# A change to a kernel

A Trainium2 kernel in raw Bass. Each change is traced through the code before it is run; then its result is given, and at the end why.

## The inputs

The reference program's inputs, by name, type and shape:

~~~text
x: float32 [4, 256, 256]
ctx_512: float32 [4, 256, 64]
L0_attn_cos: float32 [512, 16]
L0_attn_sin: float32 [512, 16]
L0_attn_Wq: float32 [256, 256]
L0_attn_Wk: float32 [256, 256]
L0_attn_Wv: float32 [256, 256]
L0_attn_Wo: float32 [256, 256]
L0_xattn_W0: float32 [8, 64, 32]
L0_xattn_a_self0: float32 [8, 32]
L0_xattn_a_neigh0: float32 [8, 32]
L0_xattn_b0: float32 [8, 32]
L0_xattn_W1: float32 [8, 256, 32]
L0_xattn_a_self1: float32 [8, 32]
L0_xattn_a_neigh1: float32 [8, 32]
L0_xattn_b1: float32 [8, 32]
L0_ffn_w1: float32 [682, 256]
L0_ffn_w3: float32 [682, 256]
L0_ffn_w2: float32 [256, 682]
L1_attn_Wq: float32 [256, 256]
L1_attn_Wk: float32 [256, 256]
L1_attn_Wv: float32 [256, 256]
L1_attn_Wo: float32 [256, 256]
L1_xattn_Wq: float32 [2048, 256]
L1_xattn_w_kc_q: float32 [16, 128, 192]
L1_xattn_w_kc_kv: float32 [16, 128, 64]
L1_xattn_W_qr: float32 [16, 192, 64]
L1_xattn_W_kr: float32 [16, 64, 64]
L1_xattn_Wo: float32 [256, 2048]
L1_ffn_gate_kernel: float32 [256, 8]
L1_ffn_wi_0: float32 [8, 256, 256]
L1_ffn_wi_1: float32 [8, 256, 256]
L1_ffn_wo: float32 [8, 256, 256]
~~~

## The kernel

This version passes the check below. Parts that the changes do not touch are left out, as marked.

~~~python
from contextlib import ExitStack
import numpy as np
import concourse.bass as bass
from concourse import mybir
F32 = mybir.dt.float32
F32R = mybir.dt.float32r
BF16 = mybir.dt.bfloat16
U32 = mybir.dt.uint32
ALU = mybir.AluOpType
ACT = mybir.ActivationFunctionType
AX = mybir.AxisListType
P = 128
B, S, D = 4, 256, 256
NPAIR = 2
TILES = B * S // P
TPP = TILES // NPAIR
PT = TPP * P
CTX = 64
GH, GO = 8, 32
HID = 682
HC = 6
HP = HC * P
AH, AD = 16, 16
MH, MK, MCQ, MR = 16, 128, 192, 64
QCH = MCQ // 2
NE = 8
# ... lines 27 to 32 stand in the diff
                  wd_qkv, wd_o, m_q, m_kcq, m_qr, m_kr, m_kckv, m_o, gate_w, moe, c_ident, c_block,
                  c_tri, c_rope, c_mrope, c_sel, c_iota, out):
    ctx = ExitStack()
    with ctx:
        def sb(name, shape, dt=F32):
            return ctx.enter_context(nc.sbuf_tensor(name, shape, dt))
        def sem(name):
            return ctx.enter_context(nc.semaphore(name))
        def over(*regions):
# ... lines 42 to 46 left out
        def carve(region, at, *dims, rows=P):
# ... lines 48 to 51 left out
            elif len(dims) == 3:
# ... lines 53 to 66 left out
        block_mask = sb("block_mask", [P, P + GH])
        rope = sb("rope", [P, 2, 2, 2, AD])
        mrope = sb("mrope", [P, 2, 2, CTX])
        sel_r = sb("sel_r", [TR, GH, P], F32R)
# ... lines 71 to 75 left out
        GF = GH * GO + GH
        GW = GF + TR
# ... lines 78 to 89 left out
        MW = sb("MW", [P, 6144])
        mq, mkcq = carve(MW, 0, 8, D), carve(MW, 2048, 2, 8, P, rows=QCH)
        mqr, mkr = carve(MW, 4096, 8, MCQ, rows=MR), carve(MW, 5632, 8, MR, rows=MR)
        raw = [carve(MW, a, b) for a, b in ((0, 2 * HP), (2 * HP, 2 * HP), (4 * HP, HC * D))]
        mkckv, mo = carve(MW, 0, MH, CTX), carve(MW, 1024, MH, D)
        WC = sb("WC", [P, 2, MH * CTX])
        WE = sb("WE", [P, MH // 2, D])
        sel = WE[0:TR, 0:4, :].rearrange("p a (b n) -> p (a b) n", b=2)
# ... lines 98 to 102 left out
        NV = P + GH
# ... lines 104 to 116 left out
        ft = [carve(A1, 1024 * i, TPP, D) for i in range(2)]
        mask = [carve(A1, 2048 + 1024 * i, TPP, D) for i in range(2)]
        sneg = [carve(A1, 4096 + 32 * i, TPP, GH) for i in range(2)]
# ... lines 120 to 123 left out
        trow = [carve(R1, 512 * i, PT, rows=TR) for i in range(2)]
# ... lines 125 to 134 left out
        nmax_d = sb("nmax_d", [P, 4, 2])
        gm, silu_m = carve(A1, 0, 4, PT), carve(A1, 2048, 2, PT)
        logits, top8, top_i = carve(A1, 3072, TILES, NE), carve(A1, 3136, TILES, 8), carve(A1, 3200, TILES, 8)
        top_f = carve(A1, 3264, TILES, 8)
        gap, w_first, w_second = carve(A1, 3328, TILES), carve(A1, 3336, TILES), carve(A1, 3344, TILES)
        pick1, pick2 = carve(A1, 3352, TILES, NE), carve(A1, 3416, TILES, NE)
        combine = carve(A1, 3480, TILES, NE)
        rec_d = sb("rec_d", [P, D])
        fold_g, fold_b = carve(A0, 0, 2, 512, rows=QCH), carve(A0, 1024, 512)
# ... lines 144 to 150 stand in the diff
        consts_ready, casts_ready = sem("consts"), sem("casts")
        pool_link, dve_link = sem("pool_link"), sem("dve_link")
        y_ready, r_done, stats_ready, rstd_ready = sem("y_ready"), sem("r_done"), sem("stats"), sem("rstd_s")
        x_ready, xt_ps, xt_ready, xl_ready = sem("x_ready"), sem("xt_ps"), sem("xt_ready"), sem("xl_ready")
        q_ps, kv_ps, f_min, f_exp, f_done, v_done = (sem("a_" + n) for n in "q_ps kv_ps min exp feat v".split())
        kva_ps, kvm_done, nd_ps, a_tok_done, at_ps, at_done = (sem("a_" + n) for n in "kva_ps kvm nd_ps tok at_ps at".split())
        wg_done, ft_ps, ft_done, tr_ps, tr_done, trow_done, tb_ps = (
            sem("b_" + n) for n in "wg ft_ps ft tr_ps tr trow tb".split())
        b_tc, b_a2, b_lr, b_e, b_exp, b_rec, b_norm = (sem("b_" + n) for n in "tc a2 lr e exp rec norm".split())
        b_pt, b_evd, b_eva, b_av, b_m, b_em, b_h = (sem("b_" + n) for n in "pt evd eva av m em h".split())
        sum_ps, sums_done, abs_done, quant = (sem("c_" + n) for n in "sum_ps sums abs quant".split())
        h1_ps, c_silu, c_g, c_hi, c_lo = (sem("c_" + n) for n in "h_ps silu g hi lo".split())
        d_zero = sem("d_zero")
        qkv_ps, d_rope, d_v, rp_ps, d_qkt = (sem("d_" + n) for n in "qkv_ps rope v rp_ps qkt".split())
        d_t1, d_s, d_max, d_exp, d_pt, d_evd, d_eva, d_av, d_fin = (
            sem("d_" + n) for n in "t1 s max exp pt evd eva av fin".split())
        fo_g, fo_gs, fo_b, fo_bs, fo_c, fo_cs, fo_e, fo_es = (
            sem("fo_" + n) for n in "g gs b bs c cs e es".split())
        kvr_done, kvt_ps, kvt_done, qc_ps, qc_done = (sem("e_" + n) for n in "kvr kvt_ps kvt qc_ps qc".split())
        e_s, e_max, e_exp, e_norm, e_pt, e_evd, e_eva, e_av, e_ctx = (
            sem("e_" + n) for n in "s max exp norm pt evd eva av ctx".split())
        lg_ps, gap_done, gap_ready, gap_exp = (sem("f_" + n) for n in "lg_ps lg gap gap_exp".split())
        m_h, m_silu, m_g, m_y, m_acc = (sem("m_" + n) for n in "h silu g y acc".split())
# ... lines 174 to 179 left out
        def _(sp):
            def load(dst, src, what):
                sp.dma_start(dst, src).then_inc(ld[what], 16)
            load(XT[:, :, 0:PT], x_t[:, :, 0:PT], "xt0")
            load(WA[:, 0:2048], wa, "wa")
            load(XT[:, :, PT:2 * PT], x_t[:, :, PT:2 * PT], "xt1")
            load(block_mask[:], c_block, "block")
            load(ident[:], c_ident, "ident")
            load(X[:], x, "x")
            for src, dst, what in zip((ffn1, ffn3, ffn2), raw, ("ffn1", "ffn3", "ffn2")):
                load(dst, src, what)
            load(wg0[:, 0:GH * GO], gat_w0, "wg0")
            load(CT[:], ctx_t, "ctxt")
            load(a_bc, gat_a.partition_broadcast(P), "ga")
            load(wg1[:, :, 0:GH * GO], gat_w1, "wg1")
            load(sel[:], c_sel, "sel")
            load(gbias[:], gat_b, "gb")
            load(tri[:], c_tri, "tri")
            load(rope[:], c_rope, "rope")
            load(mrope[:], c_mrope, "mrope")
            load(KVR[:, :, 0, :], ctx_rows, "ctxr")
# ... lines 201 to 218 stand in the diff
            sp.wait_ge(fo_e, 4)
            for e in range(NE):
                if e >= 4:
                    sp.wait_ge(m_y, 2 * 2 * (e - 3))
                sp.dma_start(MW[:, (e % 4) * 1536:(e % 4 + 1) * 1536], moe[:, e, :]).then_inc(slot_ld[e % 4], 16)
            for p in range(NPAIR):
                sp.wait_ge(x_ready, 5 * TILES + TPP * (p + 1))
                sp.dma_start(out[:, TPP * p:TPP * (p + 1), :], X[:, TPP * p:TPP * (p + 1), :]).then_inc(stored, 16)
            sp.wait_ge(stored, 16 * NPAIR)
        @block.tensor
        def _(pe):
            freed = [()] * 8
            def claim(b, *freed_by):
                for s_, v_ in freed[b]:
                    pe.wait_ge(s_, v_)
                freed[b] = freed_by
                return bank[b]
            def transpose(dst, src):
                return pe.transpose(dst, src, ident[:])
            def norm_transposes(L, p):
                pe.wait_ge(x_ready, L * TILES + TPP * (p + 1))
                for c in range(2):
                    n = (2 * (L - 1) + p) * 2 + c
                    ps = claim(6 + c, (xl_ready, n + 1) if L == 1 else (xt_ready, n + 1))
# ... lines 243 to 245 left out
            def project_out(L, p, banks, lhs, rhs, chunks):
                for tt in range(TPP):
                    n = L * TILES + TPP * p + tt
                    if tt % 2 == 0:
                        ps = claim(banks[tt // 2], (r_done, n + 2))
# ... lines 251 to 254 left out
            def project_in(p):
                pe.wait_ge(ld[f"xt{p}"], 16)
                if p == 0:
                    pe.wait_ge(ld["wa"], 16)
                for oc in range(2):
                    ps = claim(oc, (f_done, 6 * p + oc + 1))
# ... lines 261 to 264 left out
                for tt in range(TPP):
                    ps = claim(2 + tt, (f_done, 6 * p + tt + 3), (v_done, TPP * p + tt + 1))
# ... lines 267 to 270 left out
            def linear_attention(p):
                for j in range(2):
                    ps = claim(6 + j, (kvm_done, 2 * p + j + 1))
# ... lines 274 to 281 left out
                for tt in range(TPP):
                    ps = claim(tt, (a_tok_done, TPP * p + tt + 1))
# ... lines 284 to 286 left out
                        last = pe.matmul(ps[:, c * NV:(c + 1) * NV], qf[p][:, c, tt * P:(tt + 1) * P],
                                         kvm[:, tt // 2, c, :], start=True, stop=True)
                    last.then_inc(nd_ps, 1)
            def linear_out(p):
                ps = [claim(4 + c, (at_done, 2 * p + c + 1)) for c in range(2)]
                for tt in range(TPP):
                    pe.wait_ge(a_tok_done, TPP * p + tt + 1)
                    for c in range(2):
                        last = transpose(ps[c][:, tt * P:(tt + 1) * P], a_tok[:, tt % 2, c * P:(c + 1) * P])
# ... lines 296 to 304 stand in the diff
                    pe.wait_ge(b_h, 4 * p + 4)
                    pe.wait_ge(wg_done, 2)
                nch = 1 if l == 0 else 2
                def weights(c, a, b):
# ... lines 309 to 321 stand in the diff
                last.then_inc(tr_ps, 1)
            def neighbour_rows(hh):
                lp, h = hh // GH, hh % GH
                if h == 0:
                    pe.wait_ge(trow_done, lp + 1)
                ps = claim(h % 2, (b_tc, hh + 1))
                pe.matmul(ps[:], sel_r[:, h, :], trow[lp % 2], start=True, stop=True).then_inc(tb_ps, 1)
            def gat_turn(n):
                pe.wait_ge(b_norm, n + 1)
                ps = claim(2 + n % 2, moved(b_evd, b_eva, n))
# ... lines 332 to 336 left out
            def gat_mix(n):
                lp, i = n // 16, n % 16
                h, j = i // 2, i % 2
                b_ = 4 + 2 * (h // 4) + j
                if h % 4 == 0:
                    claim(b_, (b_m, 4 * lp + 2 * (h // 4) + j + 1))
                wait_moved(pe, b_evd, b_eva, n)
                q = 32 * (h % 4)
                for mt in range(2):
                    last = pe.matmul(bank[b_][q:q + GO, 0:S], ft[lp % 2][:, 2 * j + mt, h * GO:(h + 1) * GO],
                                     ptb[:, n % 2, mt * S:(mt + 1) * S], start=(mt == 0), stop=(mt == 1))
                last.then_inc(b_av, 1)
            def gat_out(p):
                pe.wait_ge(b_h, 8 + 4 * p + 4)
                for tt in range(TPP):
                    n = TILES + TPP * p + tt
                    if tt % 2 == 0:
                        ps = claim(6 + tt // 2, (r_done, n + 2))
                    for c in range(2):
                        last = transpose(ps[:, (tt % 2) * D + c * P:(tt % 2) * D + (c + 1) * P],
# ... lines 357 to 363 stand in the diff
                for k in range(GN + 6):
                    if k % 2 == 0 and 2 <= k // 2 + 1 < GN // 2:
                        neighbour_rows(k // 2 + 1)
                    if 3 <= k < GN + 3:
# ... lines 368 to 378 stand in the diff
                pe.wait_ge(abs_done, 3)
                ps = claim(5, (sums_done, 1))
                pe.matmul(ps[:, 0:3], ones[:], abs_sum[:], start=True, stop=True).then_inc(sum_ps, 1)
            def stage_c(p):
                pe.wait_ge(quant, 3)
                pe.wait_ge(xl_ready, 2 * (p + 1))
                for k in range(HC):
                    n = HC * p + k
                    for part, w in enumerate((w1t, w3t)):
                        ps = claim(2 * part + n % 2, (c_g, n + 1))
# ... lines 389 to 392 left out
                    norm_transposes(1, 1)
                    turn_context()
                for tt in range(TPP):
                    n = 2 * TILES + TPP * p + tt
                    if tt % 2 == 0:
                        ps = claim(4 + tt // 2, (r_done, n + 2))
                    for i, (k, g_) in enumerate((k, g_) for k in range(HC) for g_ in (hg_lo, hg_hi)):
                        if tt == 0:
                            pe.wait_ge(c_lo, HC * p + k + 1)
# ... lines 402 to 435 stand in the diff
                    ps = claim(q, (fo_es, q + 1))
                    for h in range(4 * q, 4 * q + 4):
                        last = pe.matmul(ps[64 * (h % 2):64 * (h % 2) + 64, (h // 2 % 2) * D:(h // 2 % 2 + 1) * D],
                                         mkckv[:, h, :], mo[:, h, :], start=True, stop=True)
                    last.then_inc(fo_e, 1)
            def stage_d(p):
                pe.wait_ge(ld["wd"], 32)
                pe.wait_ge(casts_ready, 1)
                pe.wait_ge(xt_ready, 4 + 2 * (p + 1))
                for tt in range(TPP):
                    n = TPP * p + tt
                    t = (TPP * p + tt) * P
                    ps, ps2 = claim(n % 2, (d_t1, n + 1)), claim(2 + n % 2, (d_v, n + 1))
# ... lines 449 to 459 left out
                def scores(i):
                    n, j, h = 32 * p + i, i // AH, i % AH
                    ps = claim(i % 3, (d_exp, n + 1))
# ... lines 463 to 470 left out
                def turn(i):
                    n = 32 * p + i
                    pe.wait_ge(d_exp, n + 1)
                    ps = claim(3 + i % 2, moved(d_evd, d_eva, n))
# ... lines 475 to 477 left out
                def mix(i):
                    n, j, h = 32 * p + i, i // AH, i % AH
                    g = 8 * p + 4 * j + h // 4
                    b_ = 5 + g % 2
                    if h % 4 == 0:
                        claim(b_, (d_fin, g + 1))
                    wait_moved(pe, d_evd, d_eva, n)
                    q = 32 * (h % 4)
                    for part in range(2):
                        for kt in range(2):
                            w = vp[:, 2 * j + kt, h * 32:(h + 1) * 32] if part == 0 else ones[:, 0:32]
                            last = pe.matmul(bank[b_][q:q + 32, part * S + kt * P:(part + 1) * S], w,
# ... lines 490 to 501 left out
            def turn_heads(p, tt):
                n = TPP * p + tt
                pe.wait_ge(d_rope, n + 1)
                for half in range(2):
                    ps = claim(4 + half, (d_qkt, 2 * n + half + 1))
# ... lines 507 to 509 left out
            def turn_context():
                pe.wait_ge(kvr_done, 1)
                for p in range(NPAIR):
                    ps = claim(6 + p, (kvt_done, p + 1))
# ... lines 514 to 517 left out
            def stage_e(p):
                pe.wait_ge(xt_ready, 8 + 2 * (p + 1))
                pe.wait_ge(fo_cs, 4)
                for m in range(8):
                    ps = claim(m % 4, (qc_done, 8 * p + m + 1))
                    for c in range(2):
                        last = pe.matmul(ps[:], WC[:, c, m * P:(m + 1) * P], XT[:, c, p * PT:(p + 1) * PT],
# ... lines 525 to 528 left out
                def scores(i):
                    n, j, h = 32 * p + i, i // MH, i % MH
                    ps = claim(i % 3, (e_exp, n + 1))
# ... lines 532 to 536 left out
                def turn(i):
                    n = 32 * p + i
                    pe.wait_ge(e_norm, n + 1)
                    ps = claim(3 + i % 2, moved(e_evd, e_eva, n))
# ... lines 541 to 545 left out
                def mix(i):
                    n, j, h = 32 * p + i, i // MH, i % MH
                    g = 8 * p + 4 * j + h // 4
                    b_ = 5 + g % 2
                    if h % 4 == 0:
                        claim(b_, (e_ctx, g + 1))
                    wait_moved(pe, e_evd, e_eva, n)
                    q = 64 * (h % 2)
                    for lt in range(2):
                        last = pe.matmul(bank[b_][q:q + 64, (h // 2 % 2) * S:(h // 2 % 2 + 1) * S],
# ... lines 556 to 568 left out
            def gate(p):
                pe.wait_ge(xt_ready, 12 + 2 * (p + 1))
                pe.wait_ge(ld["gate"], 16)
                ps = claim(4, (gap_done, p + 1))
# ... lines 573 to 578 left out
            def expert_in(e, p):
                pe.wait_ge(slot_ld[e % 4], 16 * (e // 4 + 1))
                slot = (e % 4) * 1536
                for mc in range(2):
                    n = (2 * e + p) * 2 + mc
                    for part in range(2):
                        w = carve(MW, slot + 512 * part, 2, D)
                        ps = claim(2 * part + n % 2, (m_g, n + 1))
# ... lines 587 to 590 left out
            def expert_out(e, p):
                g = 2 * e + p
                pe.wait_ge(m_g, 2 * g + 2)
                w = carve(MW, (e % 4) * 1536 + 1024, 2, D)
                for tp in range(2):
                    ps = claim(4 + 2 * (g % 2) + tp, (m_acc, TPP * g + 2 * tp + 2))
# ... lines 597 to 606 left out
            pe.wait_ge(ld["ident"], 16)
# ... lines 608 to 625 left out
            gate(0)
            expert_in(0, 0)
            norm_transposes(4, 1)
            gate(1)
# ... lines 630 to 635 left out
        def _(act):
            def copy(dst, src, scale=1.0):
                return act.activation(dst, src, ACT.Copy, scale=scale)
            def norm_moves(L, p):
                for c in range(2):
                    n = (2 * (L - 1) + p) * 2 + c
                    act.wait_ge(xt_ps, n + 1)
                    if L == 1:
                        copy(xh[p][:, c, :], bank[6 + c][:]).then_inc(xt_ready, 1)
                        continue
                    copy(XT[:, c, p * PT:(p + 1) * PT], bank[6 + c][:]).then_inc(xt_ready, 1)
            def stage_a(p):
                for i in range(6):
                    n = 6 * p + i
                    if i < TPP:
                        act.wait_ge(kv_ps, TPP * p + i + 1)
                        copy(vo[p][:, i, :, 0:P], bank[2 + i][:, D:2 * D].rearrange("p (c n) -> p c n", c=2))\
                            .then_inc(v_done, 1)
                    act.wait_ge(f_min, n + 1)
                    w = 512 if i < 2 else D
                    act.activation(fmin[:, n % 3, 0:w], fmin[:, n % 3, 0:w], ACT.Exp).then_inc(f_exp, 1)
            def linear_out(p):
# ... lines 658 to 674 stand in the diff
                    act.wait_ge(b_a2, 2 * hh - 2)
# ... lines 676 to 682 stand in the diff
                        neighbour_rows(k // 2 + 1)
                    if 1 <= k <= GN:
                        n = k - 1
                        act.wait_ge(b_e, n + 1)
                        if n >= 3:
                            act.wait_ge(b_pt, n - 2)
                        if n >= 4:
                            act.wait_ge(b_norm, n - 3)
                        for s in range(2):
                            last = act.activation(pb[:, n % 3, s * S:(s + 1) * S], eb[:, n % 2, s * S:(s + 1) * S],
                                                  ACT.Exp, bias=nmax_b[:, n % 4, s:s + 1], scale=-1.0,
                                                  accum_out=sum_b[:, n % 4, s:s + 1])
                        last.then_inc(b_exp, 1)
                    n = k - 4
                    if 0 <= n < GN and n % 2:
                        act.wait_ge(b_pt, n + 1)
# ... lines 699 to 724 stand in the diff
                    copy(WE[:, 2 * q:2 * q + 2, :], bank[q][:].rearrange("p (a n) -> p a n", a=2)).then_inc(fo_es, 1)
            def stage_c(p):
                if p:
                    act.wait_ge(y_ready, 2 * TILES + TPP)
                for k in range(HC + 1):
                    n = HC * p + k
                    if k < HC:
                        act.wait_ge(h1_ps, n + 1)
                        if n >= 2:
# ... lines 734 to 736 left out
                    if k:
                        act.wait_ge(c_g, n)
                        copy(hg_hi[:, k - 1, :], hg[:, (n - 1) % 2, :]).then_inc(c_hi, 1)
            def turn_context():
                for p in range(NPAIR):
                    act.wait_ge(kvt_ps, p + 1)
                    copy(KVT[:, p * PT:(p + 1) * PT], bank[6 + p][:]).then_inc(kvt_done, 1)
            def stage_d(p):
                if p == 0:
                    act.wait_ge(d_zero, 1)
                def move_heads(tt):
                    for half in range(2):
                        n = 2 * (TPP * p + tt) + half
                        act.wait_ge(rp_ps, n + 1)
                        copy(qkt[:, 4 * half:4 * half + 4, tt * P:(tt + 1) * P],
                             bank[4 + half][:].rearrange("p (c n) -> p c n", c=4)).then_inc(d_qkt, 1)
                for tt in range(TPP):
                    n = TPP * p + tt
                    act.wait_ge(qkv_ps, n + 1)
                    copy(vp[:, tt, :].rearrange("p (h i) -> p h i", h=AH)[:, :, 0:AD],
# ... lines 757 to 760 left out
                for k in range(34):
# ... lines 762 to 772 left out
                    if i >= 0 and i % 2:
# ... lines 774 to 777 left out
                        copy(ptd[:, i % 2, :], bank[3 + i % 2][:, 0:384]).then_inc(d_eva, 1)
            def stage_e(p):
                for m in range(8):
                    act.wait_ge(qc_ps, 8 * p + m + 1)
                    copy(qc[:, m, :], bank[m % 4][:]).then_inc(qc_done, 1)
                for k in range(37):
# ... lines 784 to 794 left out
                    if 0 <= i < 32 and i % 2:
# ... lines 796 to 799 left out
                        copy(pte[:, i % 2, :], bank[3 + i % 2][:]).then_inc(e_eva, 1)
                    i = k - 5
                    if i >= 0 and i % 4 == 3:
                        n, q = 32 * p + i, i // 4
                        act.wait_ge(e_av, n + 1)
                        copy(ctx_lat_t[:, 2 * (q % 4):2 * (q % 4) + 2, (q // 4) * S:(q // 4 + 1) * S],
                             bank[5 + q % 2][:].rearrange("p (a n) -> p a n", a=2)).then_inc(e_ctx, 1)
            def gate(p):
# ... lines 808 to 837 left out
            gate(0)
            expert_in(0, 0)
            norm_moves(4, 1)
            gate(1)
# ... lines 842 to 844 left out
        def _(dve):
# ... lines 846 to 850 left out
            def gat_weights():
                dve.wait_ge(ld["ga"], 16)
                dve.wait_ge(ld["wg0"], 16)
                dve.wait_ge(ld["wg1"], 16)
                for step, (w, rows, first) in enumerate(((wg0[:, :], CTX, 0), (wg1[:, 0, :], P, 2), (wg1[:, 1, :], P, 2))):
                    for k in range(2):
                        t = prod_tmp[0:rows, :]
                        link(dve.tensor_tensor(t, w[:, 0:GH * GO], a_bc[0:rows, first + k, :], ALU.mult))
                        for o in (GH * GO,) if k == 0 else (GF, GF + 32):
                            last = dve.tensor_reduce(w[:, o:o + GH], t.rearrange("p (h o) -> p h o", h=GH), AX.X, ALU.add)
                        link(last)
                    if rows == CTX or step == 2:
                        dve.sem_inc(wg_done, 1)
            def norm_stats(L, p):
                if L:
                    dve.wait_ge(x_ready, (L - 1) * TILES + TPP * (p + 1))
                for tt in range(TPP):
                    T = TPP * p + tt
                    n = L * TILES + T
                    if L < 5:
                        dve.wait_ge(y_ready, n - tt % 2 + 2)
                        b_ = {0: (6, 7), 1: (6, 7), 2: (4, 5), 3: (3, 4), 4: (3, 4)}[L][tt // 2]
                        y = bank[b_][:, (tt % 2) * D:(tt % 2 + 1) * D]
                        if L == 2:
                            dve.scalar_tensor_tensor(R[:, T, :], y, out_scale[:], X[:, T, :], ALU.mult, ALU.add)\
# ... lines 876 to 886 left out
            def norm_scale(L, p):
                dve.wait_ge(rstd_ready, 2 * L + p + 1)
                dve.wait_ge(stats_ready, 2 * L + p + 1)
                for tt in range(TPP):
                    T = TPP * p + tt
                    dve.tensor_scalar(X[:, T, :], R[:, T, :], mean_var[:, T, 0:1], rstd[:, T:T + 1],
                                      ALU.subtract, ALU.mult).then_inc(x_ready, 1)
# ... lines 894 to 917 left out
            def linear_attention(p):
                if p == 0:
                    dve.wait_ge(ld["block"], 16)
                else:
                    dve.wait_ge(nd_ps, TPP)
                for j in range(2):
                    dve.wait_ge(kva_ps, 2 * p + j + 1)
                    for c in range(2):
                        last = dve.tensor_tensor(kvm[:, j, c, :], bank[6 + j][:, c * NV:(c + 1) * NV],
                                                 block_mask[:], ALU.mult)
# ... lines 928 to 930 left out
                for tt in range(TPP):
# ... lines 932 to 939 left out
                    for c in range(2):
                        last = dve.tensor_tensor(a_tok[:, n % 2, c * P:(c + 1) * P].rearrange("p (h i) -> p h i", i=AD),
                                                 num_den[:, c, 0:P].rearrange("p (h i) -> p h i", i=AD),
                                                 d[:, c, :].unsqueeze(2).broadcast_to([P, 8, AD]), ALU.mult)
                    last.then_inc(a_tok_done, 1)
            def gat_mask(lp):
                p = lp % 2
                dve.wait_ge(x_ready, TPP * (p + 1))
                if lp >= 2:
                    dve.wait_ge(b_e, 16 * (lp - 1))
                link(dve.tensor_scalar(mask[lp % 2][:, :, :], X[:, TPP * p:TPP * (p + 1), :], 1.0, -1e10,
                                       ALU.subtract, ALU.mult))
# ... lines 952 to 963 stand in the diff
                        dve.wait_ge(b_exp, n + 1)
                        dve.reciprocal(sum_b[:, n % 4, :], sum_b[:, n % 4, :]).then_inc(b_rec, 1)
                    if k < GN and k % 16 == 0:
                        gat_mask(k // 16)
                    if k < GN:
                        n, lp, h, j = k, k // 16, k // 2, k % 2
                        if k == 0:
                            dve.wait_ge(ft_done, TPP)
                        dve.wait_ge(b_tc, h + 1)
# ... lines 973 to 975 left out
                        for s in range(2):
                            last = dve.scalar_tensor_tensor(
                                nl[:, n % 2, s * S:(s + 1) * S], tneg[:, h % 2, j * S:(j + 1) * S],
                                sneg[lp % 2][:, 2 * j + s, h % GH:h % GH + 1], a2[:, n % 2, s * S:(s + 1) * S],
# ... lines 980 to 984 left out
                        for s in range(2):
                            last = dve.tensor_tensor_reduce(eb[:, n % 2, s * S:(s + 1) * S], nl[:, n % 2, s * S:(s + 1) * S],
                                                            mask[lp % 2][:, 2 * j + s, :], 1.0, BIG, ALU.add, ALU.min,
# ... lines 988 to 995 left out
                    n = k - 6
                    if 0 <= n < GN and n // 2 % 4 == 3:
                        lp, g, j = n // 16, n // 8 % 2, n % 2
                        f = 4 * lp + 2 * g + j
                        dve.wait_ge(b_av, n + 1)
                        if f >= 2:
                            dve.wait_ge(b_h, f - 1)
                        ps = bank[4 + 2 * g + j][:, 0:S]
# ... lines 1004 to 1010 stand in the diff
                        dve.wait_ge(b_em, f + 1)
                        dve.wait_ge(b_m, f + 1)
                        dve.scalar_tensor_tensor(ht[lp % 2][:, g, j * S:(j + 1) * S], g_m[:, j, :], -1.0, g_v[:, j, :],
# ... lines 1014 to 1022 stand in the diff
                    dve.wait_ge(ld[what], 16)
                    dve.tensor_reduce(abs_sum[:, i:i + 1], w, AX.X, ALU.add,
                                      apply_absolute_value=True).then_inc(abs_done, 1)
            def weight_scales():
                dve.wait_ge(sum_ps, 1)
                for dst, f in ((half_scale, 0.5), (neg_half, -0.5), (full_scale, 1.0)):
                    last = dve.tensor_scalar(dst[:], bank[5][:, 0:3], f / (HID * D), None, ALU.mult)
                last.then_inc(sums_done, 1)
            def ternary_weights():
                dve.wait_ge(sums_done, 1)
                dve.tensor_tensor(out_scale[:], full_scale[:, 1:2], full_scale[:, 2:3], ALU.mult)
                for i, w in enumerate(raw):
# ... lines 1035 to 1038 left out
                    dve.scalar_tensor_tensor(carve(ternary, 2 * HP * i, n), w, half_scale[:, i:i + 1],
                                             below[:, 0:n], ALU.is_gt, ALU.subtract).then_inc(quant, 1)
                dve.wait_ge(quant, 3)
            def context_rope():
                dve.wait_ge(ld["ctxr"], 16)
                dve.wait_ge(ld["mrope"], 16)
                kv, hf = KVR[:, :, 0, :], CTX // 2
                dve.wait_ge(y_ready, TILES)
                for s in range(2):
                    dve.tensor_tensor(kv_cos[:, s::2, :], kv[:, s::2, :],
                                      mrope[:, 0, s, :].unsqueeze(1).broadcast_to([P, B, CTX]), ALU.mult)
                    for a in range(2):
                        last = dve.tensor_tensor(kv_sin[:, s::2, a * hf:(a + 1) * hf], kv[:, s::2, (1 - a) * hf:(2 - a) * hf],
                                                 mrope[:, 1, s, a * hf:(a + 1) * hf].unsqueeze(1).broadcast_to([P, B, hf]),
                                                 ALU.mult)
# ... lines 1054 to 1057 left out
            def x_rest(p):
                for c in range(2):
                    dve.wait_ge(xt_ready, 2 * p + c + 1)
                    dve.tensor_tensor(xl[p][:, c, :], bank[6 + c][:], xh[p][:, c, :].bitcast(F32), ALU.subtract)\
                       .then_inc(xl_ready, 1)
            def stage_c(p):
# ... lines 1064 to 1067 left out
                for k in range(HC + 1):
                    n = HC * p + k
                    if k < HC:
# ... lines 1071 to 1073 left out
                        dve.tensor_tensor(hg[:, n % 2, :], silu_c[:, n % 2, :], bank[2 + n % 2][:], ALU.mult)\
                           .then_inc(c_g, 1)
                    if k:
                        dve.wait_ge(c_hi, n)
                        dve.wait_ge(c_g, n)
                        dve.tensor_tensor(hg_lo[:, k - 1, :], hg[:, (n - 1) % 2, :], hg_hi[:, k - 1, :].bitcast(F32),
                                          ALU.subtract).then_inc(c_lo, 1)
            def stage_d(p):
                if p == 0:
                    dve.wait_ge(d_zero, 1)
                    dve.wait_ge(ld["rope"], 16)
                for tt in range(TPP):
# ... lines 1086 to 1094 left out
                    dve.tensor_tensor(heads(t1), qk, table(0, 0, AD), ALU.mult)
                    for a in range(2):
                        last = dve.tensor_tensor(heads(t2)[:, :, :, a * hf:(a + 1) * hf],
                                                 qk[:, :, :, (1 - a) * hf:(2 - a) * hf],
                                                 table(1, a * hf, (a + 1) * hf), ALU.mult)
# ... lines 1100 to 1106 left out
                for k in range(36):
# ... lines 1108 to 1125 left out
                    if i >= 0 and i % 4 == 3:
# ... lines 1127 to 1132 left out
                        dve.tensor_tensor(atd[:, q % 4, (q // 4) * S:(q // 4 + 1) * S], ps[:, 0:S], rec_d[:], ALU.mult)\
                           .then_inc(d_fin, 1)
            def stage_e(p):
                for k in range(36):
# ... lines 1137 to 1144 left out
                    if 0 <= i < 32:
# ... lines 1146 to 1150 left out
                        for s in range(2):
                            w = pe_[:, i % 3, s * S:(s + 1) * S]
                            last = dve.tensor_scalar(w, w, rec_e[:, n % 4, s:s + 1], None, ALU.mult)
# ... lines 1154 to 1161 left out
            def gate(p):
# ... lines 1163 to 1170 left out
                dve.tensor_tensor(gap[:, a:b], top8[:, a:b, 1], top8[:, a:b, 0], ALU.subtract).then_inc(gap_ready, 1)
# ... lines 1172 to 1178 left out
                link(dve.tensor_tensor(w_second[:, a:b], w_first[:, a:b], gap[:, a:b], ALU.mult))
                if p == 0:
                    dve.wait_ge(ld["iota"], 16)
                for T in range(a, b):
                    dve.tensor_scalar(pick1[:, T, :], iota8[:], top_f[:, T, 0:1], w_first[:, T:T + 1], ALU.is_equal, ALU.mult)
                    last = dve.tensor_scalar(pick2[:, T, :], iota8[:], top_f[:, T, 1:2], w_second[:, T:T + 1],
                                             ALU.is_equal, ALU.mult)
                link(last)
                link(dve.tensor_tensor(combine[:, a:b, :], pick1[:, a:b, :], pick2[:, a:b, :], ALU.add))
            def expert_gates(e, p):
                g = 2 * e + p
                for mc in range(2):
# ... lines 1191 to 1194 left out
                    dve.tensor_tensor(gm[:, n % 4, :], silu_m[:, n % 2, :], bank[2 + n % 2][:], ALU.mult)\
                       .then_inc(m_g, 1)
            def expert_sum(e, p):
                g = 2 * e + p
                for tt in range(TPP):
# ... lines 1200 to 1205 left out
                    dve.scalar_tensor_tensor(R[:, T, :], bank[4 + 2 * (g % 2) + tt // 2][:, (tt % 2) * D:(tt % 2 + 1) * D],
                                             combine[:, T, e:e + 1], (R if e else X)[:, T, :], ALU.mult, ALU.add)\
                       .then_inc(m_acc, 1)
            dve.wait_ge(ld["ident"], 16)
            dve.wait_ge(ld["tri"], 16)
            dve.tensor_copy(ident_b[:], ident[:])
            dve.wait_ge(ld["sel"], 16)
# ... lines 1213 to 1220 left out
            dve.wait_ge(ld["x"], 16)
# ... lines 1222 to 1227 left out
            dve.wait_ge(ld["gb"], 16)
# ... lines 1229 to 1245 left out
            gate(0)
            expert_gates(0, 0)
            gate(1)
# ... lines 1249 to 1259 left out
        def _(pool):
# ... lines 1261 to 1275 left out
            pool.memset(wg0[:, GF + GH:GF + 32], 0.0)
            pool.memset(wg1[:, :, GF + GH:GF + 32], 0.0)
# ... lines 1278 to 1280 left out
            def fifth(n):
# ... lines 1282 to 1285 left out
                for s in range(2):
                    last = pool.tensor_scalar(a2[:, n % 2, s * S:(s + 1) * S], tneg[:, h % 2, j * S:(j + 1) * S],
                                              sneg[n // 16 % 2][:, 2 * j + s, h % GH:h % GH + 1], 0.2, ALU.add, ALU.mult)
                last.then_inc(b_a2, 1)
            fifth(0)
            for k in range(GN + 3):
                if k + 1 < GN:
                    fifth(k + 1)
                n = k - 2
                if 0 <= n < GN:
                    pool.wait_ge(b_rec, n + 1)
                    for s in range(2):
# ... lines 1298 to 1304 stand in the diff
            pool.memset(rp, 0.0)
            pool.memset(vp, 0.0).then_inc(d_zero, 1)
            for L in range(2, 6):
                for p in range(NPAIR):
                    inverse_std(L, p)
INPUTS = ("x x_t ctx_rows ctx_t wa gat_w0 gat_w1 gat_a gat_b ffn1 ffn3 ffn2 wd_qkv wd_o m_q m_kcq m_qr m_kr "
          "m_kckv m_o gate_w moe c_ident c_block c_tri c_rope c_mrope c_sel c_iota").split()
def constants():
    ident = np.eye(P, dtype=np.float32)
# ... lines 1314 to 1326 left out
    sel = np.zeros((TR, GH, P), np.float32)
    for h in range(GH):
# ... lines 1329 to 1332 left out
def lay_out(i):
# ... lines 1334 to 1343 left out
    a["gat_w0"] = i["L0_xattn_W0"].transpose(1, 0, 2).reshape(CTX, GH * GO)
    a["gat_w1"] = chunks(i["L0_xattn_W1"].transpose(1, 0, 2).reshape(D, GH * GO))
# ... lines 1346 to 1356 left out
    a["m_q"] = i["L1_xattn_Wq"].reshape(MH, MK, D).transpose(1, 0, 2).reshape(MK, MH * D)
    a["m_kcq"] = i["L1_xattn_w_kc_q"].transpose(2, 0, 1).reshape(2, QCH, MH, MK).transpose(1, 0, 2, 3)
    a["m_qr"] = i["L1_xattn_W_qr"].transpose(2, 0, 1)
    a["m_kr"] = i["L1_xattn_W_kr"].transpose(2, 0, 1)
# ... lines 1361 to 1382 left out
~~~

## The check

Each version is built for the chip and then run in the instruction-level simulator with its race detector on. The run must end, and the outputs must be finite and agree with the reference within bounds. A version can fail by a data race, a semaphore race, a deadlock, NaN or inf, wrong values, a read of memory that it has not written, or a refusal by the build. The simulator fills memory that was never written with NaN and refuses most reads of bytes that still belong to an earlier tile. The race detector takes semaphore waits and drains, with what follows from them, as order. Queue order serves between TensorE's matmuls and transposes, except in the row-tile case below; on another engine it does not order a compute instruction's write after an earlier compute instruction's read, whatever the distance. It also counts as data races, when nothing orders them, two engines on one PSUM bank and 32-partition quadrant, reads included; two matmuls from different row tiles of one tiling mode into one bank and quadrant; and two Pool instructions in which different Q7 cores both read or both write the same 16 partitions, the cores being counted from each operand's start partition. A wait on an engine's compute instruction covers its earlier compute instructions. Most reads of SBUF or PSUM bytes last written under another tensor's name are refused, padding included.

## Change 1, to the kernel above

~~~diff
--- before.py
+++ after.py
@@ -27,6 +27,10 @@
 TR = 32 + GH
 GN = 2 * NPAIR * GH * 2
 LN_EPS = 1e-5
+FOLDS = {22: (0, "g", 0, 6), 23: (0, "g", 1, 7), 30: (0, "b", 0, 4), 31: (0, "b", 1, 4), 32: (0, "b", 2, 4),
+         33: (0, "b", 3, 4), 35: (0, "c", 0, 5), 36: (0, "c", 1, 5), 38: (0, "c", 2, 6), 39: (0, "c", 3, 6),
+         46: (1, "g", 0, 4), 47: (1, "g", 1, 5), 48: (1, "b", 0, 4), 49: (1, "b", 1, 4), 50: (1, "b", 2, 4),
+         51: (1, "b", 3, 4), 54: (1, "c", 0, 7), 55: (1, "c", 1, 7), 56: (1, "c", 2, 6), 57: (1, "c", 3, 6)}
 NEG = -1e30
 BIG = 3e38
 def build_decoder(nc, x, x_t, ctx_rows, ctx_t, wa, gat_w0, gat_w1, gat_a, gat_b, ffn1, ffn3, ffn2,
@@ -144,7 +148,7 @@
         kv_cos, kv_sin = carve(A0, 2048, TILES, CTX), carve(A0, 2560, TILES, CTX)
         bank = [ctx.enter_context(nc.psum_tensor(f"bank{i}", [P, 512], F32)) for i in range(8)]
         names = ("xt0 xt1 x wa ident block wg0 wg1 ga gb ctxt ctxr sel tri rope mrope iota ffn1 ffn3 ffn2 "
-                 "wd fold0 fold1 fold2 gate").split()
+                 "wd fold_r0 fold_b0 fold_q0 fold_r1 fold_b1 fold_q1 fold2 gate").split()
         ld = {n: sem("ld_" + n) for n in names}
         slot_ld = [sem(f"ld_slot{i}") for i in range(4)]
         stored = sem("stored")
@@ -201,18 +205,20 @@
             load(iota8[:], c_iota, "iota")
             load(gate_sb[:], gate_w, "gate")
             sp.wait_ge(quant, 3)
-            load(MW[:, 0:2048], m_q[:, 0:2048], "fold0")
-            load(mkcq, m_kcq[:, :, 0:8, :], "fold0")
-            load(mqr, m_qr[:, 0:8, :], "fold0")
-            load(mkr, m_kr[:, 0:8, :], "fold0")
+            load(mqr, m_qr[:, 0:8, :], "fold_r0")
+            load(mkr, m_kr[:, 0:8, :], "fold_r0")
+            load(mkcq, m_kcq[:, :, 0:8, :], "fold_b0")
+            load(MW[:, 0:2048], m_q[:, 0:2048], "fold_q0")
             sp.wait_ge(y_ready, TILES)
             sp.dma_start(WA[:, 0:1536], wd_qkv).then_inc(ld["wd"], 16)
             sp.dma_start(WA[:, 1536:2560], wd_o).then_inc(ld["wd"], 16)
+            sp.wait_ge(fo_g, 2)
+            load(mqr, m_qr[:, 8:16, :], "fold_r1")
+            load(mkr, m_kr[:, 8:16, :], "fold_r1")
+            sp.wait_ge(fo_b, 1)
+            load(mkcq, m_kcq[:, :, 8:16, :], "fold_b1")
             sp.wait_ge(fo_c, 2)
-            load(MW[:, 0:2048], m_q[:, 2048:4096], "fold1")
-            load(mkcq, m_kcq[:, :, 8:16, :], "fold1")
-            load(mqr, m_qr[:, 8:16, :], "fold1")
-            load(mkr, m_kr[:, 8:16, :], "fold1")
+            load(MW[:, 0:2048], m_q[:, 2048:4096], "fold_q1")
             sp.wait_ge(fo_c, 4)
             load(mkckv, m_kckv, "fold2")
             load(mo, m_o, "fold2")
@@ -296,9 +302,11 @@
                     last.then_inc(at_ps, 1)
                 pe.wait_ge(at_done, 2 * p + 2)
                 project_out(0, p, (6, 7), lambda k, tt: at0[:, k, tt * P:(tt + 1) * P], lambda k: wa_o[:, k, :], 2)
-            def node_features(lp):
+            def node_features(lp, step):
                 l, p = lp // 2, lp % 2
-                if l == 0:
+                if step:
+                    pass
+                elif l == 0:
                     pe.wait_ge(ld["ctxt"], 16)
                     pe.wait_ge(wg_done, 1)
                 else:
@@ -309,13 +317,14 @@
                     return wg0[:, a:b] if l == 0 else wg1[:, c, a:b]
                 def nodes(c, a, b):
                     return CT[:, p * PT + a:p * PT + b] if l == 0 else ht[p][:, c, a:b]
-                for tt in range(TPP):
-                    ps = claim(4 + tt % 2, (ft_done, TPP * lp + tt + 1))
+                if step < TPP:
+                    ps = claim(6 + step % 2, (ft_done, TPP * lp + step + 1))
                     for c in range(nch):
-                        last = pe.matmul(ps[:, 0:GF], nodes(c, tt * P, (tt + 1) * P), weights(c, 0, GF),
+                        last = pe.matmul(ps[:, 0:GF], nodes(c, step * P, (step + 1) * P), weights(c, 0, GF),
                                          start=(c == 0), stop=(c == nch - 1))
                     last.then_inc(ft_ps, 1)
-                ps = claim(4, (trow_done, lp + 1))
+                    return
+                ps = claim(6, (trow_done, lp + 1))
                 for c in range(nch):
                     last = pe.matmul(ps[0:TR, :], weights(c, GF, GW), nodes(c, 0, PT),
                                      start=(c == 0), stop=(c == nch - 1))
@@ -357,7 +366,8 @@
                                          ht[p][:, c, tt * P:(tt + 1) * P])
                     last.then_inc(y_ready, 1)
             def stage_b():
-                node_features(0)
+                for step in range(TPP + 1):
+                    node_features(0, step)
                 pe.wait_ge(casts_ready, 1)
                 neighbour_rows(0)
                 neighbour_rows(1)
@@ -368,11 +378,11 @@
                         gat_turn(k - 3)
                     if 5 <= k < GN + 5:
                         gat_mix(k - 5)
-                    if k % 16 == 13 and k // 16 < 3:
-                        node_features(k // 16 + 1)
-                    if k >= 23 and (k - 23) // 16 < 2 and (k - 23) % 16 < 5:
-                        fold_queries((k - 23) // 16, (k - 23) % 16)
-                    if k == 48 + 8:
+                    if 8 <= k % 16 < 13 and k // 16 < 3:
+                        node_features(k // 16 + 1, k % 16 - 8)
+                    if k in FOLDS:
+                        fold_queries(*FOLDS[k])
+                    if k == 48 + 10:
                         gat_out(0)
                 gat_out(1)
             def weight_sums():
@@ -402,34 +412,41 @@
                         last = pe.matmul(ps[:, (tt % 2) * D:(tt % 2 + 1) * D], g_[:, k, tt * P:(tt + 1) * P],
                                          w2t[:, k, :], start=(i == 0), stop=(i == 2 * HC - 1))
                     last.then_inc(y_ready, 1)
-            def fold_queries(w, step):
-                if step < 2:
-                    if step == 0:
-                        pe.wait_ge(ld[f"fold{w}"], 64)
-                    ps = claim(6 + step, (fo_gs, 2 * w + step + 1))
-                    for h in range(4 * step, 4 * step + 4):
+            def fold_queries(w, product, i, b_):
+                if product == "g":
+                    if i == 0:
+                        pe.wait_ge(ld[f"fold_r{w}"], 32)
+                    ps = claim(b_, (fo_gs, 2 * w + i + 1))
+                    for h in range(4 * i, 4 * i + 4):
                         for q in range(2):
                             at = (h % 4) * P + q * MR
                             last = pe.matmul(ps[0:QCH, at:at + MR], mqr[:, h, q * QCH:(q + 1) * QCH],
                                              mkr[:, h, :], start=True, stop=True)
                     last.then_inc(fo_g, 1)
-                elif step == 2:
-                    pe.wait_ge(fo_gs, 2 * w + 2)
-                    ps = claim(6, (fo_bs, w + 1))
-                    for h in range(8):
+                elif product == "b":
+                    ps = bank[b_]
+                    if i == 0:
+                        pe.wait_ge(fo_gs, 2 * w + 2)
+                        pe.wait_ge(ld[f"fold_b{w}"], 16)
+                        claim(b_, (fo_bs, w + 1))
+                    for h in (2 * i, 2 * i + 1):
                         for q in range(2):
                             last = pe.matmul(ps[:, h * MR:(h + 1) * MR], mkcq[:, q, h, :],
                                              fold_g[:, h // 4, (h % 4) * P + q * MR:(h % 4) * P + (q + 1) * MR],
                                              start=(q == 0), stop=(q == 1))
-                    last.then_inc(fo_b, 1)
+                    if i == 3:
+                        last.then_inc(fo_b, 1)
                 else:
-                    c = step - 3
-                    pe.wait_ge(fo_bs, w + 1)
-                    ps = claim(7 - c, (fo_cs, 2 * w + c + 1))
-                    for h in range(8):
+                    c, ps = i // 2, bank[b_]
+                    if i % 2 == 0:
+                        pe.wait_ge(fo_bs, w + 1)
+                        pe.wait_ge(ld[f"fold_q{w}"], 16)
+                        claim(b_, (fo_cs, 2 * w + c + 1))
+                    for h in range(4 * (i % 2), 4 * (i % 2) + 4):
                         last = pe.matmul(ps[:, h * MR:(h + 1) * MR], mq[:, h, c * P:(c + 1) * P],
                                          fold_b[:, h * MR:(h + 1) * MR], start=True, stop=True)
-                    last.then_inc(fo_c, 1)
+                    if i % 2:
+                        last.then_inc(fo_c, 1)
             def fold_outputs():
                 pe.wait_ge(ld["fold2"], 32)
                 for q in range(4):
@@ -658,17 +675,18 @@
                 act.wait_ge(at_ps, TPP * (p + 1))
                 for c in range(2):
                     copy(at0[:, c, :], bank[4 + c][:]).then_inc(at_done, 1)
-            def node_features(lp):
+            def node_features(lp, step):
                 u = lp % 2
-                if lp >= 2:
+                if lp >= 2 and step == 0:
                     act.wait_ge(b_e, 16 * (lp - 1))
                     act.wait_ge(b_a2, 16 * (lp - 1))
-                for tt in range(TPP):
-                    act.wait_ge(ft_ps, TPP * lp + tt + 1)
-                    copy(ft[u][:, tt, :], bank[4 + tt % 2][:, 0:GH * GO])
-                    copy(sneg[u][:, tt, :], bank[4 + tt % 2][:, GH * GO:GH * GO + GH], -1.0).then_inc(ft_done, 1)
-                act.wait_ge(tr_ps, lp + 1)
-                copy(trow[u], bank[4][0:TR, :], -1.0).then_inc(tr_done, 1)
+                if step < TPP:
+                    act.wait_ge(ft_ps, TPP * lp + step + 1)
+                    copy(ft[u][:, step, :], bank[6 + step % 2][:, 0:GH * GO])
+                    copy(sneg[u][:, step, :], bank[6 + step % 2][:, GH * GO:GH * GO + GH], -1.0).then_inc(ft_done, 1)
+                else:
+                    act.wait_ge(tr_ps, lp + 1)
+                    copy(trow[u], bank[6][0:TR, :], -1.0).then_inc(tr_done, 1)
             def neighbour_rows(hh):
                 act.wait_ge(tb_ps, hh + 1)
                 if hh >= 2:
@@ -676,7 +694,8 @@
                     act.wait_ge(b_lr, 2 * hh - 2)
                 copy(tneg[:, hh % 2, :], bank[hh % 2][:]).then_inc(b_tc, 1)
             def stage_b():
-                node_features(0)
+                for step in range(TPP + 1):
+                    node_features(0, step)
                 neighbour_rows(0)
                 for k in range(GN + 8):
                     if k % 2 == 0 and k // 2 + 1 < GN // 2:
@@ -699,26 +718,26 @@
                         if n >= 2:
                             act.wait_ge(b_av, n - 1)
                         copy(ptb[:, n % 2, :], bank[2 + n % 2][:]).then_inc(b_eva, 1)
-                    n = k - 6
+                    n = k - 7
                     if 0 <= n < GN and n // 2 % 4 == 3:
                         f = n // 8 * 2 + n % 2
                         act.wait_ge(b_m, f + 1)
                         act.activation(g_m[:, f % 2, :], g_m[:, f % 2, :], ACT.Exp).then_inc(b_em, 1)
-                    if k % 16 == 13 and k // 16 < 3:
-                        node_features(k // 16 + 1)
-                    if k >= 24 and (k - 24) // 16 < 2 and (k - 24) % 16 < 5:
-                        fold_queries((k - 24) // 16, (k - 24) % 16)
-            def fold_queries(w, step):
-                if step < 2:
-                    act.wait_ge(fo_g, 2 * w + step + 1)
-                    copy(fold_g[:, step, :], bank[6 + step][0:QCH, :]).then_inc(fo_gs, 1)
-                elif step == 2:
+                    if k - 1 in FOLDS:
+                        fold_queries(*FOLDS[k - 1])
+                    if 8 <= k % 16 < 13 and k // 16 < 3:
+                        node_features(k // 16 + 1, k % 16 - 8)
+            def fold_queries(w, product, i, b_):
+                if product == "g":
+                    act.wait_ge(fo_g, 2 * w + i + 1)
+                    copy(fold_g[:, i, :], bank[b_][0:QCH, :]).then_inc(fo_gs, 1)
+                elif product == "b" and i == 3:
                     act.wait_ge(fo_b, w + 1)
-                    copy(fold_b, bank[6][:]).then_inc(fo_bs, 1)
-                else:
-                    c = step - 3
+                    copy(fold_b, bank[b_][:]).then_inc(fo_bs, 1)
+                elif product == "c" and i % 2:
+                    c = i // 2
                     act.wait_ge(fo_c, 2 * w + c + 1)
-                    copy(WC[:, c, w * 512:(w + 1) * 512], bank[7 - c][:]).then_inc(fo_cs, 1)
+                    copy(WC[:, c, w * 512:(w + 1) * 512], bank[b_][:]).then_inc(fo_cs, 1)
             def fold_outputs():
                 for q in range(4):
                     act.wait_ge(fo_e, q + 1)
@@ -952,12 +971,12 @@
             def split_rows(lp):
                 dve.wait_ge(tr_done, lp + 1)
                 rest = trow[lp % 2][32:TR, :]
-                dve.scalar_tensor_tensor(rest, bank[4][32:TR, :], -1.0, rest.bitcast(F32), ALU.mult, ALU.subtract)\
+                dve.scalar_tensor_tensor(rest, bank[6][32:TR, :], -1.0, rest.bitcast(F32), ALU.mult, ALU.subtract)\
                    .then_inc(trow_done, 1)
             def stage_b():
                 split_rows(0)
                 for k in range(GN + 9):
-                    if k % 16 == 14 and k // 16 < 3:
+                    if k % 16 == 13 and k // 16 < 3:
                         split_rows(k // 16 + 1)
                     n = k - 2
                     if 0 <= n < GN:
@@ -1004,7 +1023,7 @@
                         bias = gbias[:, 2 * (lp // 2) + g:2 * (lp // 2) + g + 1]
                         dve.tensor_scalar(g_v[:, j, :], ps, bias, 0.0, ALU.add, ALU.max)
                         dve.tensor_scalar(g_m[:, j, :], ps, bias, 0.0, ALU.add, ALU.min).then_inc(b_m, 1)
-                    n = k - 7
+                    n = k - 8
                     if 0 <= n < GN and n // 2 % 4 == 3:
                         lp, g, j = n // 16, n // 8 % 2, n % 2
                         f = 4 * lp + 2 * g + j
@@ -1014,9 +1033,9 @@
                                                  ALU.add, ALU.add).then_inc(b_h, 1)
                     if k == 20:
                         context_rope()
-                    if k == 48 + 9:
+                    if k == 48 + 11:
                         norm_stats(1, 0)
-                    if k == 48 + 12:
+                    if k == 48 + 14:
                         norm_scale(1, 0)
             def weight_abs():
                 for i, (w, what) in enumerate(zip(raw, ("ffn1", "ffn3", "ffn2"))):
@@ -1298,7 +1317,7 @@
                         w = pb[:, n % 3, s * S:(s + 1) * S]
                         last = pool.tensor_scalar(w, w, sum_b[:, n % 4, s:s + 1], 1.0, ALU.mult, ALU.mult)
                     last.then_inc(b_norm, 1)
-                if k == 48 + 9:
+                if k == 48 + 11:
                     inverse_std(1, 0)
             inverse_std(1, 1)
             pool.wait_ge(y_ready, 2 * TILES)
~~~

### Trace

1. The hunks in order.
- FOLDS: maps k to (w, product, i, bank), banks 4 to 7.
- names: `fold0`, `fold1` become six semaphores.
- SP: order and waits of the MW loads.
- PE `node_features`: one step per call, banks 6/7 instead of 4/5.
- PE `stage_b`: steps at k%16 = 8..12, folds by table, `gat_out(0)` at 58.
- PE `fold_queries`: b in four parts, c in two per half.
- ACT: the same splits; exp of g_m at n+7; folds at k-1.
- DVE: `split_rows` reads bank 6 at k%16 = 13; b_h at n+8; norm 1,0 at 59 and 62.
- Pool: `inverse_std(1, 0)` at 59.

2. Loads. `fold_r0` receives two increments of 16 and PE waits 32, the full sum. `fold_b0` and `fold_q0` have one load each and a wait of 16. The Trainium skill's DMA page makes only the full count mean landed, and each wait here takes the full count. The count of semaphores grows by four (25 names to 29), and the printed lists stay far below 256.

3. Is an MW slice overwritten while still read? mqr and mkr (4096..6144) are read only by g. SP waits `fo_g, 2`, attached to the last g matmul of w=0. mkcq is read by b, and SP waits `fo_b, 1`, which part i=3 raises. mq is read by c, and SP waits `fo_c, 2`, raised at k=36 and 39. fold2 writes MW 0..5120 after `fo_c, 4`; PE had by then issued and completed g and b of w=1, having waited for their loads. No slice is exposed.

4. Who holds which bank? `gat_mix(k-5)` uses bank 4 at k%16 = 5,7,9,11; bank 5 at 6,8,10,12; bank 6 at 13,15,1,3; bank 7 at 14,0,2,4. It claims only at h%4 == 0, so its later mixes would not wait for an intruder in the middle.
- node_features: 6,7,6,7,6 at 8..12. Both banks are idle there.
- k=22, 23: banks 6, 7 at residues 6, 7. Idle.
- 30..33: bank 4 at residues 14,15,0,1. Idle until 37.
- 35, 36: bank 5 at 3, 4, before its claim at 38.
- 38, 39: bank 6 at 6, 7, before node_features at 40.
- 46, 47: banks 4, 5; 48..51: bank 4, before 53.
- 54, 55: bank 7 at 6, 7. 56, 57: bank 6 at 8, 9; `k // 16 < 3` keeps node_features out.
- `gat_out(0)` at 58: banks 6, 7, before the mix claims at 61, 62.
No interval is entered by another user.

5. Do the claims carry the evacuation? Node step 2 claims bank 6 and waits `ft_done` 4lp+1; step 4 waits 4lp+3. After it bank 6 is freed by `trow_done`, raised by DVE, which itself waited `tr_done` on ACT's copy, so both readers are covered. b registers `fo_bs` at i=0 although parts 1..3 follow; the next claim, at 37 or 53, waits that count, which ACT raises only after `fo_b`. For c, `fo_cs` is likewise registered at the first half and raised after the second. `gat_out` waits `fo_cs` 4 on bank 6 and 3 on bank 7.

6. Does the bank move create a cycle at the start? Bank 6 was last claimed by `project_out(0, 1, ...)`, freed by r_done 6 and then r_done 8 for bank 7. DVE raises these in `norm_stats(0, 1)`. The top-level DVE order is left out. The printed stage_b calls only `norm_stats(1, 0)`, and its mask at k=16 needs x_ready 8, so nothing printed puts that norm behind `split_rows(0)`.

7. Cycle at the first hand-over. PE k=12 issues the row matmul. ACT k=12 copies it at its end, and before that needs b_e 12 and no later PE step. DVE k=13 begins with `split_rows(1)`. PE k=13 claims bank 6 for mix(8) and waits trow_done 2. PE k=14 runs `neighbour_rows(8)` on the same count. ACT k=12 asks nothing of PE k=13, so this closes.

8. A middle hand-over. Node features of lp=2 at PE k=24 wait b_h 4: f=3, n=15, DVE k=23, which needs b_em 4 from ACT k=22, which needs b_m from DVE k=21. For lp=3, PE k=40 waits b_h 8 from DVE 39. Bank 6 there also waits fo_cs 2: ACT k=40 runs the fold before node_features, and needs only PE 39. Had the two ACT calls stood the other way round, ACT would wait for ft_ps from a PE that waits for fo_cs; the printed order has `if k - 1 in FOLDS` first.

9. Tight fold waits. PE k=48 waits fo_gs 4. ACT k=48 supplies it after neighbour_rows(25), which PE issued at the top of k=48, and after exp(47), which needs b_pt 45 from PE 47. PE k=35 waits fo_bs 1 from ACT 34. PE k=54 waits fo_bs 2 from ACT 52. All precede.

10. SBUF reuse. ft[0] for lp=2 is written by ACT from k=24 after ft_ps 9, which PE issues after mix(18), so the reads by mix(15) are complete. sneg[0] is read by DVE and Pool for n≤15; step 0 waits b_e 16 and b_a2 16, which also serves the later steps on ACT. trow[0] at k=28 follows neighbour_rows(7) at PE k=12 through tr_ps. fold_g of w=1 is written after fo_g 3, later on PE than all b reads of w=0; fold_b of w=1 after fo_b 2, later than the c reads.

11. Accumulation. Each b column pair is start at q=0 and stop at q=1 back to back. The PSUM page says a first matmul clears the bits of the bank, not the data, so finished columns survive. Part boundaries fall between heads, and the mixes in between go to other banks. All 512 columns are written before each copy.

12. The tail. b_h 12 comes at DVE k=55, before `gat_out(0)` at 58. ACT 58 raises fo_cs 4 with PE's turn(55) as its latest PE need, which is issued before gat_out. DVE 59 reads banks 6, 7 and raises r_done 12. Pool k=59 has already issued fifth(60) before its inverse_std. DVE 62 scales. The last b_em is at ACT k=70 of 72, the last b_h at DVE 71 of 73. `gat_out(1)` stands after the loop with its wait of 16.

13. Weighing. No fault was found in the printed lines. The riskiest new access is bank 6, passed from fold c to the node features to DVE's split and back to the mix; `claim(6, (trow_done, lp + 1))`, with DVE's `tr_done` wait, closes it, and ACT's fold-before-node order avoids the cycle. The remaining doubt is the unprinted DVE order around `norm_stats(0, 1)`. The forecast is a pass.

Verdict before the run: it passes the check (chance of passing: 86 in 100).

### Result

The version passed the check.

## Why change 1 passed

A near version deadlocked:

~~~text
DeadlockException: Deadlock detected!
simulate(): machine quiescent with 19 timeline(s) still parked — deadlock:
  Core 0: PE waits for ACT, ACT waits for PE.
  Core 0: PE is stuck at I-759 (Matmult, kernel.py:323): fo_cs (Sem208) is 1 and must be >= 2. ACT I-4420 (Activation, kernel.py:655) would add 1, but comes 2 instructions after I-4417, where ACT is stuck; 2 more instructions would add to it.
  Core 0: ACT is stuck at I-4417 (Activation, kernel.py:655): b_ft_ps (Sem159) is 12 and must be >= 13. PE I-760 (Matmult, kernel.py:323) would add 1, but comes 1 instruction after
~~~

From that version to this one:

~~~diff
--- before.py
+++ after.py
@@ -383,5 +383,5 @@
                     if k in FOLDS:
                         fold_queries(*FOLDS[k])
-                    if k == 48 + 8:
+                    if k == 48 + 10:
                         gat_out(0)
                 gat_out(1)
@@ -724,8 +724,8 @@
                         act.wait_ge(b_m, f + 1)
                         act.activation(g_m[:, f % 2, :], g_m[:, f % 2, :], ACT.Exp).then_inc(b_em, 1)
+                    if k - 1 in FOLDS:
+                        fold_queries(*FOLDS[k - 1])
                     if 8 <= k % 16 < 13 and k // 16 < 3:
                         node_features(k // 16 + 1, k % 16 - 8)
-                    if k - 1 in FOLDS:
-                        fold_queries(*FOLDS[k - 1])
             def fold_queries(w, product, i, b_):
                 if product == "g":
@@ -1034,7 +1034,7 @@
                     if k == 20:
                         context_rope()
-                    if k == 48 + 9:
+                    if k == 48 + 11:
                         norm_stats(1, 0)
-                    if k == 48 + 12:
+                    if k == 48 + 14:
                         norm_scale(1, 0)
             def weight_abs():
@@ -1318,5 +1318,5 @@
                         last = pool.tensor_scalar(w, w, sum_b[:, n % 4, s:s + 1], 1.0, ALU.mult, ALU.mult)
                     last.then_inc(b_norm, 1)
-                if k == 48 + 9:
+                if k == 48 + 11:
                     inverse_std(1, 0)
             inverse_std(1, 1)
~~~

The fragile place is bank 6 at k = 40. `FOLDS` puts fold c of w = 0 there at k = 38 and 39. PE's first node step for lp = 3 then claims bank 6 and waits fo_cs 2. ACT raises that count in its own trip k = 40, because it handles `FOLDS[k - 1]`. In the passing version `if k - 1 in FOLDS:` stands before ACT's `node_features`, so nothing before the copy out of bank 6 waits on PE's claim: its fo_c 2 comes from PE's trip 39, and the tb_ps 22 that ACT's trip waits for first comes from `neighbour_rows(21)` at the top of PE's k = 40, ahead of the claim.

The near version had the two calls the other way round. ACT first waited ft_ps for 4 * 3 + 0 + 1 = 13, which only the matmul behind PE's blocked one (I-760, the second of the two chunks) would raise. The message shows this pair: PE waits for fo_cs 2 with 1, ACT for b_ft_ps 13 with 12, and the missing fo_cs increment comes two ACT instructions later.

The near version had a second cycle, never reached and so not run. At k = 56 PE issues the first half of fold c on bank 6 and registers fo_cs 4. `gat_out(0)` at `48 + 8` would claim bank 6 in the same trip, while the fo_c increment behind that count comes from PE's k = 57. With `48 + 10`, PE has issued both halves first. The rule comes from the code and the message: a wait cannot depend on an instruction queued behind it.

On a chip. No chip run of this version is shown, and a pass in the simulator leaves that open.

The trace in hindsight. The forecast was right. Step 8 decided it: it named the exact cycle of the near version and the ACT order that avoids it. Steps 4 and 12 place `gat_out(0)` after fold c at 56 and 57.

Step 8 is false in "needs only PE 39": ACT's trip 40 first waits tb_ps 22, from `neighbour_rows(21)` at the top of PE's k = 40. That matmul stands before the blocked claim, so the conclusion stands.

Step 12 is false in "PE's turn(55) as its latest PE need". ACT's trip 58 waits tb_ps 31, from `neighbour_rows(30)` at the top of PE's k = 58, before turn(55). Its exp of n = 57 waits b_pt 55, likely turn(54) at k = 57, since that increment is left out. The conclusion stands.

Step 6 rested on left-out DVE order; the pass settles it. Step 2's "far below 256" suits the 134 printed names, but by the message's ids (b_ft_ps 159, fo_cs 208) the last printed one would be 233.

To carry over. When PSUM work is rescheduled across engines, check for each claim that the evacuation it waits for stands on its own queue before any wait for the claimant's next result. Check also that no other user claims the bank between the parts of a split product whose release count is registered at the first part.
